# Rescheduled batch and feature rounds, split the row-buffer ring from the transposed ring, and overlapped the last quarter's first dense layer with its sums

A Trainium2 kernel in raw Bass, reviewed for correctness before it was run.

## The reference

~~~python
import numpy as np
import jax
import jax.numpy as jnp
def _softmax(x, axis=-1):
    return jax.nn.softmax(x, axis=axis)
def _gelu(x):
    return jax.nn.gelu(x, approximate=True)
def _silu(x):
    return jax.nn.silu(x)
def _sigmoid(x):
    return jax.nn.sigmoid(x)
def _layernorm(x, axis=-1, eps=1e-05):
    m = jnp.mean(x, axis=axis, keepdims=True)
    v = jnp.var(x, axis=axis, keepdims=True)
    return (x - m) / jnp.sqrt(v + eps)
def _scatter_add(tgt, idx, src, axis=0):
    return tgt.at[idx].add(src)
def _segment_sum(src, seg, n):
    return jax.ops.segment_sum(src, seg, n)
kernel_name = 'mk_dlrm_tower_d1_rec_r8_1a3c7e'
def setup_inputs(seed: int=0):
    np.random.seed(seed)
    _w = jnp.asarray
    def _rec_inputs():
        import jax
        import jax.numpy as jnp
        _tk = jax.random.key(seed)
        dense_ctx = jax.random.normal(jax.random.fold_in(_tk, 190), (1024, 16), jnp.float32)
        ids = jnp.stack([jax.random.randint(jax.random.fold_in(_tk, 200 + f), (1024,), 0, v, jnp.int32) for f, v in enumerate([12500, 1000, 1250, 12500, 1250, 1250, 125000, 1250, 1250, 1250, 1250, 1250, 1250, 125000, 12500, 1250, 125000, 1250, 1250, 1000, 12500, 12500, 12500, 1000, 1250, 1250, 12500, 1000, 1000, 1000, 1250, 1250])], axis=1)
        tbl_0 = 0.05 * jax.random.normal(jax.random.fold_in(_tk, 500 + 0), (12500, 64), jnp.float32)
        tbl_1 = 0.05 * jax.random.normal(jax.random.fold_in(_tk, 500 + 1), (1000, 64), jnp.float32)
        tbl_2 = 0.05 * jax.random.normal(jax.random.fold_in(_tk, 500 + 2), (1250, 64), jnp.float32)
        tbl_3 = 0.05 * jax.random.normal(jax.random.fold_in(_tk, 500 + 3), (12500, 64), jnp.float32)
        tbl_4 = 0.05 * jax.random.normal(jax.random.fold_in(_tk, 500 + 4), (1250, 64), jnp.float32)
        tbl_5 = 0.05 * jax.random.normal(jax.random.fold_in(_tk, 500 + 5), (1250, 64), jnp.float32)
        tbl_6 = 0.05 * jax.random.normal(jax.random.fold_in(_tk, 500 + 6), (125000, 64), jnp.float32)
        tbl_7 = 0.05 * jax.random.normal(jax.random.fold_in(_tk, 500 + 7), (1250, 64), jnp.float32)
        tbl_8 = 0.05 * jax.random.normal(jax.random.fold_in(_tk, 500 + 8), (1250, 64), jnp.float32)
        tbl_9 = 0.05 * jax.random.normal(jax.random.fold_in(_tk, 500 + 9), (1250, 64), jnp.float32)
        tbl_10 = 0.05 * jax.random.normal(jax.random.fold_in(_tk, 500 + 10), (1250, 64), jnp.float32)
        tbl_11 = 0.05 * jax.random.normal(jax.random.fold_in(_tk, 500 + 11), (1250, 64), jnp.float32)
        tbl_12 = 0.05 * jax.random.normal(jax.random.fold_in(_tk, 500 + 12), (1250, 64), jnp.float32)
        tbl_13 = 0.05 * jax.random.normal(jax.random.fold_in(_tk, 500 + 13), (125000, 64), jnp.float32)
        tbl_14 = 0.05 * jax.random.normal(jax.random.fold_in(_tk, 500 + 14), (12500, 64), jnp.float32)
        tbl_15 = 0.05 * jax.random.normal(jax.random.fold_in(_tk, 500 + 15), (1250, 64), jnp.float32)
        tbl_16 = 0.05 * jax.random.normal(jax.random.fold_in(_tk, 500 + 16), (125000, 64), jnp.float32)
        tbl_17 = 0.05 * jax.random.normal(jax.random.fold_in(_tk, 500 + 17), (1250, 64), jnp.float32)
        tbl_18 = 0.05 * jax.random.normal(jax.random.fold_in(_tk, 500 + 18), (1250, 64), jnp.float32)
        tbl_19 = 0.05 * jax.random.normal(jax.random.fold_in(_tk, 500 + 19), (1000, 64), jnp.float32)
        tbl_20 = 0.05 * jax.random.normal(jax.random.fold_in(_tk, 500 + 20), (12500, 64), jnp.float32)
        tbl_21 = 0.05 * jax.random.normal(jax.random.fold_in(_tk, 500 + 21), (12500, 64), jnp.float32)
        tbl_22 = 0.05 * jax.random.normal(jax.random.fold_in(_tk, 500 + 22), (12500, 64), jnp.float32)
        tbl_23 = 0.05 * jax.random.normal(jax.random.fold_in(_tk, 500 + 23), (1000, 64), jnp.float32)
        tbl_24 = 0.05 * jax.random.normal(jax.random.fold_in(_tk, 500 + 24), (1250, 64), jnp.float32)
        tbl_25 = 0.05 * jax.random.normal(jax.random.fold_in(_tk, 500 + 25), (1250, 64), jnp.float32)
        tbl_26 = 0.05 * jax.random.normal(jax.random.fold_in(_tk, 500 + 26), (12500, 64), jnp.float32)
        tbl_27 = 0.05 * jax.random.normal(jax.random.fold_in(_tk, 500 + 27), (1000, 64), jnp.float32)
        tbl_28 = 0.05 * jax.random.normal(jax.random.fold_in(_tk, 500 + 28), (1000, 64), jnp.float32)
        tbl_29 = 0.05 * jax.random.normal(jax.random.fold_in(_tk, 500 + 29), (1000, 64), jnp.float32)
        tbl_30 = 0.05 * jax.random.normal(jax.random.fold_in(_tk, 500 + 30), (1250, 64), jnp.float32)
        tbl_31 = 0.05 * jax.random.normal(jax.random.fold_in(_tk, 500 + 31), (1250, 64), jnp.float32)
        _rk = jax.random.fold_in(_tk, 7)
        W_top1 = 0.0441942 * jax.random.normal(jax.random.fold_in(_tk, 801), (512, 512), jnp.float32)
        W_top2 = 0.0441942 * jax.random.normal(jax.random.fold_in(_tk, 802), (512, 256), jnp.float32)
        W_top3 = 0.0625 * jax.random.normal(jax.random.fold_in(_tk, 803), (256, 1), jnp.float32)
        b_top1 = jnp.zeros((512,), jnp.float32)
        b_top2 = jnp.zeros((256,), jnp.float32)
        return (dense_ctx, ids, tbl_0, tbl_1, tbl_2, tbl_3, tbl_4, tbl_5, tbl_6, tbl_7, tbl_8, tbl_9, tbl_10, tbl_11, tbl_12, tbl_13, tbl_14, tbl_15, tbl_16, tbl_17, tbl_18, tbl_19, tbl_20, tbl_21, tbl_22, tbl_23, tbl_24, tbl_25, tbl_26, tbl_27, tbl_28, tbl_29, tbl_30, tbl_31, W_top1, b_top1, W_top2, b_top2, W_top3)
    dense_ctx, ids, tbl_0, tbl_1, tbl_2, tbl_3, tbl_4, tbl_5, tbl_6, tbl_7, tbl_8, tbl_9, tbl_10, tbl_11, tbl_12, tbl_13, tbl_14, tbl_15, tbl_16, tbl_17, tbl_18, tbl_19, tbl_20, tbl_21, tbl_22, tbl_23, tbl_24, tbl_25, tbl_26, tbl_27, tbl_28, tbl_29, tbl_30, tbl_31, W_top1, b_top1, W_top2, b_top2, W_top3 = _rec_inputs()
    def _L0_rec_setup():
        import jax, jax.numpy as jnp
        import numpy as np
        FIELDS = 32
        EMBED = 64
        PAIRS = FIELDS * (FIELDS - 1) // 2
        BATCH = 256
        key = jax.random.key(seed)
        k1, k2 = jax.random.split(key)
        x = jax.random.normal(k1, (BATCH, FIELDS, EMBED), dtype=jnp.float32)
        kernel = jax.random.normal(k2, (EMBED, PAIRS, EMBED), dtype=jnp.float32) * 0.05
        return {'x': x, 'kernel': kernel}
    _L0_rec_all = _L0_rec_setup()
    _L0_rec_in = {k: v for k, v in _L0_rec_all.items() if k in ('kernel',)}
    del _L0_rec_all
    return {'dense_ctx': dense_ctx, 'ids': ids, 'tbl_0': tbl_0, 'tbl_1': tbl_1, 'tbl_2': tbl_2, 'tbl_3': tbl_3, 'tbl_4': tbl_4, 'tbl_5': tbl_5, 'tbl_6': tbl_6, 'tbl_7': tbl_7, 'tbl_8': tbl_8, 'tbl_9': tbl_9, 'tbl_10': tbl_10, 'tbl_11': tbl_11, 'tbl_12': tbl_12, 'tbl_13': tbl_13, 'tbl_14': tbl_14, 'tbl_15': tbl_15, 'tbl_16': tbl_16, 'tbl_17': tbl_17, 'tbl_18': tbl_18, 'tbl_19': tbl_19, 'tbl_20': tbl_20, 'tbl_21': tbl_21, 'tbl_22': tbl_22, 'tbl_23': tbl_23, 'tbl_24': tbl_24, 'tbl_25': tbl_25, 'tbl_26': tbl_26, 'tbl_27': tbl_27, 'tbl_28': tbl_28, 'tbl_29': tbl_29, 'tbl_30': tbl_30, 'tbl_31': tbl_31, 'W_top1': W_top1, 'b_top1': b_top1, 'W_top2': W_top2, 'b_top2': b_top2, 'W_top3': W_top3, 'L0_rec_kernel': _L0_rec_in['kernel']}
def reference(dense_ctx, ids, tbl_0, tbl_1, tbl_2, tbl_3, tbl_4, tbl_5, tbl_6, tbl_7, tbl_8, tbl_9, tbl_10, tbl_11, tbl_12, tbl_13, tbl_14, tbl_15, tbl_16, tbl_17, tbl_18, tbl_19, tbl_20, tbl_21, tbl_22, tbl_23, tbl_24, tbl_25, tbl_26, tbl_27, tbl_28, tbl_29, tbl_30, tbl_31, W_top1, b_top1, W_top2, b_top2, W_top3, L0_rec_kernel):
    import jax
    import jax.numpy as jnp
    def _L0_rec_ref(x, kernel):
        import jax, jax.numpy as jnp
        import numpy as np
        FIELDS = 32
        EMBED = 64
        PAIRS = FIELDS * (FIELDS - 1) // 2
        BATCH = 256
        iu, ju = jnp.triu_indices(FIELDS, k=1)
        p = x[:, iu, :]
        q = x[:, ju, :]
        result = jnp.einsum('bpe,fpe,bpf->bp', p, kernel, q)
        return result
    e = jnp.stack([tbl_0[ids[:, 0]], tbl_1[ids[:, 1]], tbl_2[ids[:, 2]], tbl_3[ids[:, 3]], tbl_4[ids[:, 4]], tbl_5[ids[:, 5]], tbl_6[ids[:, 6]], tbl_7[ids[:, 7]], tbl_8[ids[:, 8]], tbl_9[ids[:, 9]], tbl_10[ids[:, 10]], tbl_11[ids[:, 11]], tbl_12[ids[:, 12]], tbl_13[ids[:, 13]], tbl_14[ids[:, 14]], tbl_15[ids[:, 15]], tbl_16[ids[:, 16]], tbl_17[ids[:, 17]], tbl_18[ids[:, 18]], tbl_19[ids[:, 19]], tbl_20[ids[:, 20]], tbl_21[ids[:, 21]], tbl_22[ids[:, 22]], tbl_23[ids[:, 23]], tbl_24[ids[:, 24]], tbl_25[ids[:, 25]], tbl_26[ids[:, 26]], tbl_27[ids[:, 27]], tbl_28[ids[:, 28]], tbl_29[ids[:, 29]], tbl_30[ids[:, 30]], tbl_31[ids[:, 31]]], axis=1)
    z = _L0_rec_ref(e, L0_rec_kernel)
    z = z.reshape(z.shape[0], -1)
    h = jnp.concatenate([z, dense_ctx], axis=1)
    h = jnp.maximum(h @ W_top1 + b_top1, 0.0)
    h = jnp.maximum(h @ W_top2 + b_top2, 0.0)
    y = h @ W_top3
    return y
_drawn_inputs = setup_inputs
def setup_inputs(seed=0):
    import zlib
    import numpy as np
    out = dict(_drawn_inputs(seed))
    spreads = {'b_top1': (0.0, 0.1), 'b_top2': (0.0, 0.1)}
    factors = {'tbl_0': 6.197,
     'tbl_1': 6.113,
     'tbl_2': 5.718,
     'tbl_3': 5.913,
     'tbl_4': 4.778,
     'tbl_5': 6.412,
     'tbl_6': 5.676,
     'tbl_7': 4.985,
     'tbl_8': 5.711,
     'tbl_9': 5.567,
     'tbl_10': 5.607,
     'tbl_11': 5.314,
     'tbl_12': 5.136,
     'tbl_13': 5.064,
     'tbl_14': 5.751,
     'tbl_15': 5.475,
     'tbl_16': 5.1,
     'tbl_17': 5.818,
     'tbl_18': 5.001,
     'tbl_19': 5.562,
     'tbl_20': 5.455,
     'tbl_21': 5.715,
     'tbl_22': 6.205,
     'tbl_23': 5.841,
     'tbl_24': 5.831,
     'tbl_25': 5.346,
     'tbl_26': 5.593,
     'tbl_27': 5.615,
     'tbl_28': 5.826,
     'tbl_29': 5.536,
     'tbl_30': 5.4,
     'tbl_31': 6.05}
    for name, (base, spread) in spreads.items():
        noise = np.random.default_rng([zlib.crc32(name.encode()), seed]).standard_normal(out[name].shape)
        drawn = base * np.exp(spread * noise) if base else spread * noise
        out[name] = jnp.asarray(drawn.astype(out[name].dtype))
    for name, factor in factors.items():
        out[name] = (out[name] * factor).astype(out[name].dtype)
    return out
~~~

## The kernel before

This version passed the check below.

~~~python
import concourse.bass as bass
from concourse import mybir
from contextlib import ExitStack
BATCH, FIELDS, EMBED, DENSE = 1024, 32, 64, 16
H1, H2 = 512, 256
P = 128
PAIRS = FIELDS * (FIELDS - 1) // 2
QUARTERS = 4
QB = BATCH // QUARTERS
BT = QB // P
PACKS = FIELDS // 2
GROUP = 4
GF = 2 * GROUP
W = 2 * QB
SLOTS = 24
TRING = 3
FRING = 8
ARING = 6
DRING = 2
BATCH_GROUPS = {k: (() if k < GROUP else (0,) if k < 3 * GROUP else (0, 1)) for k in range(PACKS)}
F_UNITS = [(k, tuple(range(m, min(m + 2, k)))) for k in range(1, PACKS)
           for m in range(0, k, 2) if m // GROUP not in BATCH_GROUPS[k]]
B_UNITS = [(k, j, t) for k in range(PACKS) for j in BATCH_GROUPS[k] for t in range(BT)]
B_BLOCKS = [(k, j) for k in range(PACKS) for j in BATCH_GROUPS[k]]
NF, NBU = len(F_UNITS), len(B_UNITS)
BURST = 4
ROUNDS = NF // BURST
LAST = QUARTERS * ROUNDS
COL, PACK_COL, _at = {}, [], 0
for _k in range(PACKS):
    PACK_COL.append(_at)
    for _f, _ms in F_UNITS:
        if _f == _k:
            for _m in _ms:
                COL[_k, _m] = slice(_at, _at + P)
                _at += P
            if len(_ms) == 1:
                COL[_k, _k] = slice(_at, _at + EMBED)
                _at += EMBED
    for _j in BATCH_GROUPS[_k]:
        COL[_k, "group", _j] = slice(_at, _at + GF * EMBED)
        _at += GF * EMBED
PACK_COL.append(_at)
KCOLS = _at
def burst_sums(r):
    sums = [(u, n) for u in range(r * BURST, (r + 1) * BURST) for n in range(2)]
    return sorted(sums, key=lambda un: un[1] == 1 and len(F_UNITS[un[0]][1]) == 1)
Z_SLOT = {un: (at % 4, 2 * r + at // 4) for r in range(ROUNDS) for at, un in enumerate(burst_sums(r))}
FREE = [Z_SLOT[u, 1] for u, (_, ms) in enumerate(F_UNITS) if len(ms) == 1]
FREE_GROUPS = sorted({g for g, _ in FREE})
def order():
    out = []
    for r in range(LAST + 1):
        q, at = divmod(r, ROUNDS)
        feature = [("F", q, at * BURST + n) for n in range(BURST)] if r < LAST else []
        q, at = divmod(r - 1, ROUNDS)
        batch = [("B", q, at * BURST + n) for n in range(BURST)] if r else []
        mixed = [x for n in range(BURST) for x in feature[n:n + 1] + batch[n:n + 1]]
        out.append(mixed)
    return out
ORDER = order()
COUNT = {unit: n + 1 for n, unit in enumerate(x for units in ORDER for x in units)}
QUARTER_DONE = [max(COUNT["F", q, NF - 1], COUNT["B", q, NBU - 1]) for q in range(QUARTERS)]
def on_vector(q, u):
    n = q * NBU + u
    return n % 3 == 0 or n >= QUARTERS * NBU - 6
VECTOR_UNITS = [(q, u) for q in range(QUARTERS) for u in range(NBU) if on_vector(q, u)]
SCALAR_UNITS = [(q, u) for q in range(QUARTERS) for u in range(NBU) if not on_vector(q, u)]
def pairs_due(r):
    q, at = divmod(r, ROUNDS)
    if r >= LAST:
        return []
    last = F_UNITS[at * BURST + BURST - 1][0] // 2
    first = F_UNITS[at * BURST - 1][0] // 2 + 1 if at else 0
    return [q * PACKS // 2 + j for j in range(first, last + 1)]
def before_sums(r):
    return pairs_due(r)[:1] if r > ROUNDS else []
def after_sums(r):
    return pairs_due(r)[len(before_sums(r)):]
TURN_ROUND, PIECE_ROUND = 2, 3
PIECES = 4
PIECE_BANKS = (2, 2, 2, 1)
PER_QUARTER = sum(PIECE_BANKS)
def piece_after(r):
    q, at = divmod(r, ROUNDS)
    return (q - 1, at - PIECE_ROUND) if q and r < LAST and 0 <= at - PIECE_ROUND < PIECES else None
def turned_after(r):
    q, at = divmod(r, ROUNDS)
    return q - 1 if q and r < LAST and at == TURN_ROUND else None
def piece_count(q, piece):
    return q * PER_QUARTER + sum(PIECE_BANKS[:piece + 1])
def prep_uses():
    out = [("pair", j) for j in pairs_due(0)]
    for r in range(LAST + 1):
        if turned_after(r) is not None:
            out.append(("turn", turned_after(r)))
        out += [("pair", j) for j in before_sums(r + 1) + after_sums(r + 1)]
    return out + [("turn", QUARTERS - 1)]
PREP_COUNT = {use: n + 1 for n, use in enumerate(prep_uses())}
def turns():
    out = []
    for r, units in enumerate(ORDER):
        out += units
        if piece_after(r):
            out.append(("piece",) + piece_after(r))
    return out + [("piece", QUARTERS - 1, piece) for piece in range(PIECES)]
TURNS = turns()
TURN_OF = {who: a for a, who in enumerate(TURNS)}
def build(nc, ids, tables, kmat, dense, w1, b1, w2, b2, w3, sel, sel_dense, ident, y):
    fp32, i32 = mybir.dt.float32, mybir.dt.int32
    ALU, ACT, AX = mybir.AluOpType, mybir.ActivationFunctionType, mybir.AxisListType
    ctx = ExitStack()
    with ctx:
        def sb(name, shape, dt=fp32):
            return ctx.enter_context(nc.sbuf_tensor(name, shape, dt))
        def sem(name):
            return ctx.enter_context(nc.semaphore(name))
        ids_sb = sb("ids_sb", [P, BATCH // P, FIELDS], i32)
        ident_sb = sb("ident_sb", [P, P])
        sel_sb = sb("sel_sb", [P, 62])
        sel_dense_sb = sb("sel_dense_sb", [P, QUARTERS, len(FREE_GROUPS), 32])
        w1_sb = sb("w1_sb", [P, 4, H1])
        w2_sb = sb("w2_sb", [P, H1 // P, H2])
        w3_sb = sb("w3_sb", [P, H2 // P])
        b1_sb = sb("b1_sb", [P, H1 // P])
        b2_sb = sb("b2_sb", [P, H2 // P])
        dense_sb = sb("dense_sb", [P, QB])
        k_sb = sb("k_sb", [P, KCOLS])
        raw = sb("raw", [P, SLOTS, BT, 2 * EMBED])
        xt = sb("xt", [P, SLOTS, QB])
        prod = sb("prod", [P, FRING, 4, QB])
        prod_a = sb("prod_a", [P, ARING, 2, GF, EMBED])
        prod_d = sb("prod_d", [P, DRING, 2, GF, EMBED])
        zb = sb("zb", [P, 2, BT, 2 * P])
        zt = sb("zt", [P, W])
        zbt = sb("zbt", [P, 2, QB])
        h1 = sb("h1", [P, H1 // P, QB])
        h2 = sb("h2", [P, H2 // P, QB])
        y_sb = sb("y_sb", [1, 2, QB])
        t_ps = ctx.enter_context(nc.psum_tensor("t_ps", [P, TRING, 4, QB], fp32))
        prep_ps = ctx.enter_context(nc.psum_tensor("prep_ps", [P, W], fp32))
        z_ps = ctx.enter_context(nc.psum_tensor("z_ps", [P, W], fp32))
        ids_in, ident_in, sel_in, weights_in = sem("ids_in"), sem("ident_in"), sem("sel_in"), sem("weights_in")
        k_in = [sem(f"k_in{k}") for k in range(PACKS)]
        gathered = [sem(f"gathered{s}") for s in range(SLOTS)]
        prep_done, prep_copied = sem("prep_done"), sem("prep_copied")
        t_done, prod_done, summed, z_copied = sem("t_done"), sem("prod_done"), sem("summed"), sem("z_copied")
        reduced_a, reduced_d = sem("reduced_a"), sem("reduced_d")
        layer_done, layer_copied = sem("layer_done"), sem("layer_copied")
        y_stored = [sem(f"y_stored{n}") for n in range(2)]
        block = ctx.enter_context(nc.Block())
        def slot_of(q, k):
            return (q * PACKS + k) % SLOTS
        def pair_copied(q, k):
            return PREP_COUNT["pair", (q * PACKS + k) // 2]
        @block.sync
        def _(sp):
            sp.dma_start(ids_sb[:], ids).then_inc(ids_in, 16)
            sp.dma_start(sel_sb[:], sel).then_inc(sel_in, 16)
            sp.dma_start(sel_dense_sb[:], sel_dense).then_inc(sel_in, 16)
            for k in range(1, PACKS):
                if k >= GROUP:
                    sp.wait_ge(prep_done, PREP_COUNT["pair", (k - GROUP) // 2])
                cols = slice(PACK_COL[k], PACK_COL[k + 1])
                sp.dma_start(k_sb[:, cols], kmat[:, cols]).then_inc(k_in[k], 16)
        @block.gpsimd
        def _(pool):
            pool.wait_ge(ids_in, 16)
            for p in range(QUARTERS * PACKS):
                q, k = divmod(p, PACKS)
                if p >= SLOTS:
                    before_q, before_k = divmod(p - SLOTS, PACKS)
                    pool.wait_ge(prep_done, pair_copied(before_q, before_k))
                    if before_k < 2 * GROUP:
                        pool.wait_ge(prod_done, COUNT["B", before_q, NBU - 1])
                for f in range(2):
                    for t in range(BT):
                        nc.gpsimd.indirect_dma_start(
                            raw[:, p % SLOTS, t, f * EMBED:(f + 1) * EMBED], None, tables[2 * k + f],
                            bass.IndirectOffsetOnAxis(ap=ids_sb[:, q * BT + t, 2 * k + f:2 * k + f + 1], axis=0),
                        ).then_inc(gathered[p % SLOTS], 16)
        @block.scalar
        def _(act):
            act.dma_start(ident_sb[:], ident).then_inc(ident_in, 16)
            act.dma_start(dense_sb[:], dense).then_inc(sel_in, 16)
            def load_weights():
                for dst, src in ((w1_sb, w1), (w2_sb, w2), (w3_sb, w3), (b1_sb, b1), (b2_sb, b2)):
                    act.dma_start(dst[:], src).then_inc(weights_in, 16)
            def copy_pair(j):
                act.wait_ge(prep_done, PREP_COUNT["pair", j])
                if 2 * j >= SLOTS:
                    act.wait_ge(prod_done, QUARTER_DONE[(2 * j - SLOTS) // PACKS])
                s = 2 * j % SLOTS
                nc.scalar.activation(xt[:, s:s + 2, :], prep_ps[:], ACT.Copy).then_inc(prep_copied, 1)
            def copy_turned(q):
                act.wait_ge(prep_done, PREP_COUNT["turn", q])
                if q:
                    act.wait_ge(layer_done, piece_count(q - 1, 1))
                nc.scalar.activation(zbt[:], prep_ps[:], ACT.Copy).then_inc(prep_copied, 1)
            def copy_z(q):
                act.wait_ge(summed, (q + 1) * ROUNDS)
                if q:
                    act.wait_ge(layer_done, piece_count(q - 1, 1))
                nc.scalar.activation(zt[:], z_ps[:], ACT.Copy).then_inc(z_copied, 1)
            def sum_along(q, u):
                own = SCALAR_UNITS.index((q, u)) % ARING
                act.wait_ge(prod_done, COUNT["B", q, u])
                if q >= 2 and u == 1:
                    act.wait_ge(prep_done, PREP_COUNT["turn", q - 2])
                k, j, t = B_UNITS[u]
                col = B_BLOCKS.index((k, j)) * 2 * GF
                for n in range(2):
                    for f in range(GF):
                        last = nc.scalar.activation(prod_a[:, own, n, f, :], prod_a[:, own, n, f, :], ACT.Copy,
                                                    accum_out=zb[:, q % 2, t, col + n * GF + f:col + n * GF + f + 1])
                last.then_inc(reduced_a, 1)
            def copy_layer(q, piece):
                slot = TURN_OF["piece", q, piece] % TRING
                if q == 0 and piece == 0:
                    act.wait_ge(weights_in, 80)
                for n in range(PIECE_BANKS[piece]):
                    act.wait_ge(layer_done, piece_count(q, piece) - PIECE_BANKS[piece] + n + 1)
                    if piece < 2:
                        m = 2 * piece + n
                        nc.scalar.activation(h1[:, m, :], t_ps[:, slot, 2 * n, :], ACT.Relu,
                                             bias=b1_sb[:, m:m + 1]).then_inc(layer_copied, 1)
                    elif piece == 2:
                        nc.scalar.activation(h2[:, n, :], t_ps[:, slot, 2 * n, :], ACT.Relu,
                                             bias=b2_sb[:, n:n + 1]).then_inc(layer_copied, 1)
                    else:
                        if q >= 2:
                            act.wait_ge(y_stored[q % 2], 16 * (q // 2))
                        nc.scalar.activation(y_sb[:, q % 2, :], t_ps[0:1, slot, 0, :],
                                             ACT.Copy).then_inc(layer_copied, 1)
                if piece == PIECES - 1:
                    act.wait_ge(layer_copied, piece_count(q, piece))
                    act.dma_start(y[:, q * QB:(q + 1) * QB], y_sb[:, q % 2, :]).then_inc(y_stored[q % 2], 16)
            for j in pairs_due(0):
                copy_pair(j)
            for r in range(LAST + 1):
                if piece_after(r):
                    copy_layer(*piece_after(r))
                if turned_after(r) is not None:
                    copy_turned(turned_after(r))
                for j in before_sums(r + 1):
                    copy_pair(j)
                if r and r % ROUNDS == 0:
                    copy_z(r // ROUNDS - 1)
                for j in after_sums(r + 1):
                    copy_pair(j)
                if r == ROUNDS // 2:
                    load_weights()
                for kind, q, u in ORDER[r]:
                    if kind == "B" and not on_vector(q, u):
                        sum_along(q, u)
            copy_turned(QUARTERS - 1)
            for piece in range(PIECES):
                copy_layer(QUARTERS - 1, piece)
            for n in range(2):
                act.wait_ge(y_stored[n], 16 * QUARTERS // 2)
        @block.vector
        def _(dve):
            def feature_multiply(q, u, r):
                k, ms = F_UNITS[u]
                slot, own = TURN_OF["F", q, u] % TRING, u % FRING
                here, before = slot_of(q, k), slot_of(q, k - 1)
                dve.wait_ge(prep_copied, pair_copied(q, k))
                if r >= 2 and u % BURST == 0:
                    dve.wait_ge(summed, r - 1)
                dve.wait_ge(t_done, COUNT["F", q, u])
                if len(ms) == 2:
                    nc.vector.tensor_tensor(prod[:, own], t_ps[:, slot],
                                            xt[:, here:here + 1, :].broadcast_to([P, 4, QB]),
                                            ALU.mult).then_inc(prod_done, 1)
                else:
                    nc.vector.tensor_tensor(prod[:, own, 0:4:2, :], t_ps[:, slot, 0:4:2, :],
                                            xt[:, here:here + 1, :].broadcast_to([P, 2, QB]), ALU.mult)
                    nc.vector.tensor_tensor(prod[EMBED:P, own, 1, :], t_ps[EMBED:P, slot, 1, :],
                                            xt[EMBED:P, before, :], ALU.mult)
                    nc.vector.tensor_tensor(prod[0:EMBED, own, 1, :], t_ps[0:EMBED, slot, 3, :],
                                            xt[0:EMBED, here, :], ALU.mult).then_inc(prod_done, 1)
            def batch_multiply(q, u):
                k, j, t = B_UNITS[u]
                slot, first = TURN_OF["B", q, u] % TRING, slot_of(q, GROUP * j)
                if on_vector(q, u):
                    n = VECTOR_UNITS.index((q, u))
                    out = prod_d[:, n % DRING]
                    if n >= DRING:
                        dve.wait_ge(reduced_d, n - DRING + 1)
                else:
                    n = SCALAR_UNITS.index((q, u))
                    out = prod_a[:, n % ARING]
                    if n >= ARING:
                        dve.wait_ge(reduced_a, n - ARING + 1)
                dve.wait_ge(t_done, COUNT["B", q, u])
                nc.vector.tensor_tensor(
                    out.rearrange("p n (g c) f -> p n g (c f)", g=GROUP),
                    t_ps[:, slot].rearrange("p (n h) (g w) -> p n (h g) w", n=2, w=2 * EMBED),
                    raw[:, first:first + GROUP, t, :].unsqueeze(1).broadcast_to([P, 2, GROUP, 2 * EMBED]),
                    ALU.mult).then_inc(prod_done, 1)
            def sum_along(q, u):
                n = VECTOR_UNITS.index((q, u))
                k, j, t = B_UNITS[u]
                col = B_BLOCKS.index((k, j)) * 2 * GF
                dve.wait_ge(prod_done, COUNT["B", q, u])
                if q >= 2 and n and VECTOR_UNITS[n - 1][0] < q:
                    dve.wait_ge(prep_done, PREP_COUNT["turn", q - 2])
                nc.vector.tensor_reduce(zb[:, q % 2, t, col:col + 2 * GF],
                                        prod_d[:, n % DRING].rearrange("p n c f -> p (n c) f"),
                                        AX.X, ALU.add).then_inc(reduced_d, 1)
            waiting = None
            for r in range(LAST + 1):
                for kind, q, u in ORDER[r]:
                    if kind == "F":
                        feature_multiply(q, u, r)
                    else:
                        batch_multiply(q, u)
                    if waiting:
                        sum_along(*waiting)
                    waiting = (q, u) if kind == "B" and on_vector(q, u) else None
            if waiting:
                sum_along(*waiting)
        @block.tensor
        def _(pe):
            def take_turn(a):
                if a >= TRING:
                    who = TURNS[a - TRING]
                    if who[0] == "piece":
                        pe.wait_ge(layer_copied, piece_count(*who[1:]))
                    else:
                        pe.wait_ge(prod_done, COUNT[who])
                return a % TRING
            def feature_transform(q, u):
                k, ms = F_UNITS[u]
                slot = take_turn(TURN_OF["F", q, u])
                pe.wait_ge(prep_copied, pair_copied(q, ms[-1] if len(ms) == 2 else k))
                if q == 0:
                    pe.wait_ge(k_in[k], 16)
                for i, m in enumerate(ms):
                    cols, x = COL[k, m], slot_of(q, m)
                    nc.tensor.matmul(t_ps[:, slot, i, :], k_sb[0:EMBED, cols], xt[0:EMBED, x, :], start=True, stop=True)
                    last = nc.tensor.matmul(t_ps[:, slot, 2 + i, :], k_sb[EMBED:P, cols], xt[EMBED:P, x, :],
                                            start=True, stop=True)
                if len(ms) == 1:
                    cols, xa, xb = COL[k, k], slot_of(q, k - 1), slot_of(q, k)
                    nc.tensor.matmul(t_ps[EMBED:P, slot, 1, :], k_sb[0:EMBED, cols], xt[0:EMBED, xa, :],
                                     start=True, stop=True)
                    last = nc.tensor.matmul(t_ps[0:EMBED, slot, 3, :], k_sb[EMBED:P, cols], xt[EMBED:P, xb, :],
                                            start=True, stop=True)
                last.then_inc(t_done, 1)
            def batch_transform(q, u):
                k, j, t = B_UNITS[u]
                slot = take_turn(TURN_OF["B", q, u])
                pe.wait_ge(prep_copied, pair_copied(q, k))
                if q == 0:
                    pe.wait_ge(k_in[k], 16)
                cols, x = COL[k, "group", j], slot_of(q, k)
                nc.tensor.matmul(t_ps[:, slot, 0:2, :], xt[0:EMBED, x, t * P:(t + 1) * P], k_sb[0:EMBED, cols],
                                 start=True, stop=True)
                nc.tensor.matmul(t_ps[:, slot, 2:4, :], xt[EMBED:P, x, t * P:(t + 1) * P], k_sb[EMBED:P, cols],
                                 start=True, stop=True).then_inc(t_done, 1)
            def transpose_pair(j):
                q, k = divmod(2 * j, PACKS)
                if PREP_COUNT["pair", j] > 1:
                    pe.wait_ge(prep_copied, PREP_COUNT["pair", j] - 1)
                for p in (2 * j, 2 * j + 1):
                    pe.wait_ge(gathered[p % SLOTS], 32 * BT * (p // SLOTS + 1))
                    for t in range(BT):
                        at = (p % 2 * BT + t) * P
                        last = nc.tensor.transpose(prep_ps[:, at:at + P], raw[:, p % SLOTS, t, :], ident_sb[:])
                last.then_inc(prep_done, 1)
            def turn_sums(q):
                pe.wait_ge(prep_copied, PREP_COUNT["turn", q] - 1)
                pe.wait_ge(reduced_a, sum(x[0] <= q for x in SCALAR_UNITS))
                pe.wait_ge(reduced_d, sum(x[0] <= q for x in VECTOR_UNITS))
                for c in range(2):
                    for t in range(BT):
                        at = c * QB + t * P
                        last = nc.tensor.transpose(prep_ps[:, at:at + P], zb[:, q % 2, t, c * P:(c + 1) * P], ident_sb[:])
                last.then_inc(prep_done, 1)
            def feature_sums(r):
                q, at = divmod(r, ROUNDS)
                pe.wait_ge(prod_done, COUNT["F", q, at * BURST + BURST - 1])
                if at == 0 and q:
                    pe.wait_ge(z_copied, q)
                for u, n in burst_sums(at):
                    group, pos = Z_SLOT[u, n]
                    rows, weights = slice(32 * group, 32 * group + 32), sel_sb[:, 30 - 2 * pos:62 - 2 * pos]
                    own = u % FRING
                    if n == 0 or len(F_UNITS[u][1]) == 2:
                        last = nc.tensor.matmul(z_ps[rows, :], weights, prod[:, own, 2 * n:2 * n + 2, :],
                                                start=(pos == 0), stop=(pos == 15 and group not in FREE_GROUPS))
                    else:
                        last = nc.tensor.matmul(z_ps[rows, 0:QB], weights, prod[:, own, 2, :], start=False, stop=False)
                if at == ROUNDS - 1:
                    for n, group in enumerate(FREE_GROUPS):
                        last = nc.tensor.matmul(z_ps[32 * group:32 * group + 32, QB:W], sel_dense_sb[:, q, n, :],
                                                dense_sb[:], start=False, stop=True)
                last.then_inc(summed, 1)
            def layer(q, piece):
                slot = take_turn(TURN_OF["piece", q, piece])
                if piece == 0:
                    pe.wait_ge(z_copied, q + 1)
                    pe.wait_ge(prep_copied, PREP_COUNT["turn", q])
                    if q == 0:
                        pe.wait_ge(weights_in, 80)
                if piece < 2:
                    for n in range(2):
                        m = 2 * piece + n
                        for t in range(4):
                            z = zt[:, t * QB:(t + 1) * QB] if t < 2 else zbt[:, t - 2, :]
                            last = nc.tensor.matmul(t_ps[:, slot, 2 * n, :], w1_sb[:, t, m * P:(m + 1) * P], z,
                                                    start=(t == 0), stop=(t == 3))
                        last.then_inc(layer_done, 1)
                elif piece == 2:
                    for n in range(2):
                        for t in range(H1 // P):
                            if n == 0:
                                pe.wait_ge(layer_copied, q * PER_QUARTER + t + 1)
                            last = nc.tensor.matmul(t_ps[:, slot, 2 * n, :], w2_sb[:, t, n * P:(n + 1) * P], h1[:, t, :],
                                                    start=(t == 0), stop=(t == H1 // P - 1))
                        last.then_inc(layer_done, 1)
                else:
                    for t in range(H2 // P):
                        pe.wait_ge(layer_copied, q * PER_QUARTER + H1 // P + t + 1)
                        last = nc.tensor.matmul(t_ps[0:1, slot, 0, :], w3_sb[:, t:t + 1], h2[:, t, :],
                                                start=(t == 0), stop=(t == H2 // P - 1))
                    last.then_inc(layer_done, 1)
            pe.wait_ge(ident_in, 16)
            for j in pairs_due(0):
                transpose_pair(j)
            pe.wait_ge(sel_in, 48)
            for r in range(LAST + 1):
                for kind, q, u in ORDER[r]:
                    if kind == "F":
                        feature_transform(q, u)
                    else:
                        batch_transform(q, u)
                if piece_after(r):
                    layer(*piece_after(r))
                if turned_after(r) is not None:
                    turn_sums(turned_after(r))
                for j in before_sums(r + 1):
                    transpose_pair(j)
                if r:
                    feature_sums(r - 1)
                for j in after_sums(r + 1):
                    transpose_pair(j)
            turn_sums(QUARTERS - 1)
            for piece in range(PIECES):
                layer(QUARTERS - 1, piece)
def kernel(dense_ctx, ids, W_top1, b_top1, W_top2, b_top2, W_top3, L0_rec_kernel, **tables):
    import numpy as np
    import concourse.bacc as bacc
    from concourse.bass_utils import run_bass_kernel_spmd
    def pair(i, j):
        return i * (2 * FIELDS - 1 - i) // 2 + (j - i - 1)
    k_epf = np.ascontiguousarray(np.asarray(L0_rec_kernel).transpose(2, 1, 0))
    w1 = np.asarray(W_top1)
    kmat = np.zeros((P, KCOLS), k_epf.dtype)
    w1_rows = np.zeros((4, P, H1), w1.dtype)
    sel = np.zeros((P, 62), np.float32)
    sel[:EMBED, 30] = 1
    sel[EMBED:, 31] = 1
    sel_dense = np.zeros((P, QUARTERS, len(FREE_GROUPS), 32), np.float32)
    for u, (k, ms) in enumerate(F_UNITS):
        for n in range(2):
            group, pos = Z_SLOT[u, n]
            row = 32 * group + 2 * pos
            for i, m in enumerate(ms):
                begin = COL[k, m].start
                for c in range(2):
                    p = pair(2 * m + n, 2 * k + c)
                    kmat[n * EMBED:(n + 1) * EMBED, begin + c * EMBED:begin + (c + 1) * EMBED] = k_epf[:, p]
                    w1_rows[i, row + c] = w1[p]
            if len(ms) == 1 and n == 0:
                above, within = pair(2 * k - 2, 2 * k - 1), pair(2 * k, 2 * k + 1)
                kmat[:EMBED, COL[k, k]] = k_epf[:, above]
                kmat[EMBED:, COL[k, k]] = k_epf[:, within].T
                w1_rows[1, row] = w1[within]
                w1_rows[1, row + 1] = w1[above]
    for at, (k, j) in enumerate(B_BLOCKS):
        begin = COL[k, "group", j].start
        for n in range(2):
            for f in range(GF):
                p = pair(GF * j + f, 2 * k + n)
                kmat[n * EMBED:(n + 1) * EMBED, begin + f * EMBED:begin + (f + 1) * EMBED] = k_epf[:, p].T
                tile, row = divmod(at * 2 * GF + n * GF + f, P)
                w1_rows[2 + tile, row] = w1[p]
    for d in range(DENSE):
        group, pos = FREE[d // 2]
        for q in range(QUARTERS):
            sel_dense[32 * q + d, q, FREE_GROUPS.index(group), 2 * pos + d % 2] = 1
        w1_rows[1, 32 * group + 2 * pos + d % 2] = w1[PAIRS + d]
    dense = np.zeros((P, QB), np.asarray(dense_ctx).dtype)
    for q in range(QUARTERS):
        dense[32 * q:32 * q + DENSE] = np.asarray(dense_ctx)[q * QB:(q + 1) * QB].T
    def tiles(a):
        a = np.asarray(a)
        return np.ascontiguousarray(a.reshape(-1, P, a.shape[1]).transpose(1, 0, 2))
    arrays = {
        "ids": np.ascontiguousarray(np.asarray(ids).reshape(BATCH // P, P, FIELDS).transpose(1, 0, 2)),
        "kmat": kmat,
        "dense": dense,
        "w1": np.ascontiguousarray(w1_rows.transpose(1, 0, 2)),
        "b1": np.ascontiguousarray(np.asarray(b_top1).reshape(-1, P).T),
        "w2": tiles(W_top2),
        "b2": np.ascontiguousarray(np.asarray(b_top2).reshape(-1, P).T),
        "w3": np.ascontiguousarray(np.asarray(W_top3).reshape(-1, P).T),
        "sel": sel,
        "sel_dense": sel_dense,
        "ident": np.eye(P, dtype=np.float32),
    }
    for f in range(FIELDS):
        arrays[f"tbl_{f}"] = np.ascontiguousarray(tables[f"tbl_{f}"])
    nc = bacc.Bacc("TRN2", target_bir_lowering=False, num_devices=1)
    aps = {n: nc.dram_tensor(n, a.shape, mybir.dt.from_np(a.dtype), kind="ExternalInput").ap()
           for n, a in arrays.items()}
    y = nc.dram_tensor("y", (1, BATCH), mybir.dt.float32, kind="ExternalOutput").ap()
    build(nc, tables=[aps.pop(f"tbl_{f}") for f in range(FIELDS)], y=y, **aps)
    r = run_bass_kernel_spmd(nc, [arrays], core_ids=[0])
    return r.results[0]["y"].reshape(BATCH, 1)
~~~

## The change

The change removes the trailing extra round by spreading the last quarter's batch units over its own seven rounds, and places batch units ahead of feature units in each round. Gathered rows get their own slot map: packs 0–7, which the batch multiplies re-read, are double-buffered per quarter, and packs 8–15 are freed as soon as they are transposed. The batch sums are turned in two halves, and the first dense layer's contraction is reordered so that in the last quarter most of it runs before the final half is ready. The vector/scalar split of the reductions is rebalanced.

~~~diff
--- before.py
+++ after.py
@@ -11,9 +11,11 @@
 PACKS = FIELDS // 2
 GROUP = 4
 GF = 2 * GROUP
 W = 2 * QB
-SLOTS = 24
+XRING = 24
+HELD = 2 * GROUP
+SLOTS = PACKS + HELD
 TRING = 3
 FRING = 8
 ARING = 6
 DRING = 2
@@ -47,56 +49,59 @@
     return sorted(sums, key=lambda un: un[1] == 1 and len(F_UNITS[un[0]][1]) == 1)
 Z_SLOT = {un: (at % 4, 2 * r + at // 4) for r in range(ROUNDS) for at, un in enumerate(burst_sums(r))}
 FREE = [Z_SLOT[u, 1] for u, (_, ms) in enumerate(F_UNITS) if len(ms) == 1]
 FREE_GROUPS = sorted({g for g, _ in FREE})
+B_ALL = [("B", q, u) for q in range(QUARTERS) for u in range(NBU)]
+B_BEGIN = [BURST * max(0, r - 1) for r in range(LAST - ROUNDS + 2)]
+B_BEGIN += [B_BEGIN[-1] + -(-NBU * n // (ROUNDS - 1)) for n in range(1, ROUNDS)]
 def order():
     out = []
-    for r in range(LAST + 1):
+    for r in range(LAST):
         q, at = divmod(r, ROUNDS)
-        feature = [("F", q, at * BURST + n) for n in range(BURST)] if r < LAST else []
-        q, at = divmod(r - 1, ROUNDS)
-        batch = [("B", q, at * BURST + n) for n in range(BURST)] if r else []
-        mixed = [x for n in range(BURST) for x in feature[n:n + 1] + batch[n:n + 1]]
-        out.append(mixed)
+        feature = [("F", q, at * BURST + n) for n in range(BURST)]
+        batch = B_ALL[B_BEGIN[r]:B_BEGIN[r + 1]]
+        out.append(batch + feature)
     return out
 ORDER = order()
 COUNT = {unit: n + 1 for n, unit in enumerate(x for units in ORDER for x in units)}
 QUARTER_DONE = [max(COUNT["F", q, NF - 1], COUNT["B", q, NBU - 1]) for q in range(QUARTERS)]
 def on_vector(q, u):
     n = q * NBU + u
-    return n % 3 == 0 or n >= QUARTERS * NBU - 6
+    return n % 5 in (0, 2) or n >= QUARTERS * NBU - 3
 VECTOR_UNITS = [(q, u) for q in range(QUARTERS) for u in range(NBU) if on_vector(q, u)]
 SCALAR_UNITS = [(q, u) for q in range(QUARTERS) for u in range(NBU) if not on_vector(q, u)]
+def packs_of(unit):
+    kind, q, u = unit
+    k, ms = F_UNITS[u] if kind == "F" else (B_UNITS[u][0], ())
+    return [q * PACKS + x for x in ms + (k,)]
+FIRST_USE = {}
+for _r, _units in enumerate(ORDER):
+    for _x in _units:
+        for _p in packs_of(_x):
+            FIRST_USE.setdefault(_p // 2, _r)
 def pairs_due(r):
-    q, at = divmod(r, ROUNDS)
-    if r >= LAST:
-        return []
-    last = F_UNITS[at * BURST + BURST - 1][0] // 2
-    first = F_UNITS[at * BURST - 1][0] // 2 + 1 if at else 0
-    return [q * PACKS // 2 + j for j in range(first, last + 1)]
+    return [j for j in sorted(FIRST_USE) if FIRST_USE[j] - (j >= PACKS) == r]
 def before_sums(r):
     return pairs_due(r)[:1] if r > ROUNDS else []
 def after_sums(r):
     return pairs_due(r)[len(before_sums(r)):]
-TURN_ROUND, PIECE_ROUND = 2, 3
+TURN_ROUNDS, PIECE_ROUND = (ROUNDS - 1, ROUNDS + 2), 3
 PIECES = 4
 PIECE_BANKS = (2, 2, 2, 1)
 PER_QUARTER = sum(PIECE_BANKS)
 def piece_after(r):
     q, at = divmod(r, ROUNDS)
-    return (q - 1, at - PIECE_ROUND) if q and r < LAST and 0 <= at - PIECE_ROUND < PIECES else None
-def turned_after(r):
-    q, at = divmod(r, ROUNDS)
-    return q - 1 if q and r < LAST and at == TURN_ROUND else None
+    return (q - 1, at - PIECE_ROUND) if q and 0 <= at - PIECE_ROUND < PIECES else None
+def turns_after(r):
+    return [(q, c) for q in range(QUARTERS) for c in range(2) if q * ROUNDS + TURN_ROUNDS[c] == r]
 def piece_count(q, piece):
     return q * PER_QUARTER + sum(PIECE_BANKS[:piece + 1])
 def prep_uses():
     out = [("pair", j) for j in pairs_due(0)]
-    for r in range(LAST + 1):
-        if turned_after(r) is not None:
-            out.append(("turn", turned_after(r)))
+    for r in range(LAST):
+        out += [("turn",) + x for x in turns_after(r)]
         out += [("pair", j) for j in before_sums(r + 1) + after_sums(r + 1)]
-    return out + [("turn", QUARTERS - 1)]
+    return out + [("turn", QUARTERS - 1, 1)]
 PREP_COUNT = {use: n + 1 for n, use in enumerate(prep_uses())}
 def turns():
     out = []
     for r, units in enumerate(ORDER):
@@ -126,9 +131,9 @@
         b2_sb = sb("b2_sb", [P, H2 // P])
         dense_sb = sb("dense_sb", [P, QB])
         k_sb = sb("k_sb", [P, KCOLS])
         raw = sb("raw", [P, SLOTS, BT, 2 * EMBED])
-        xt = sb("xt", [P, SLOTS, QB])
+        xt = sb("xt", [P, XRING, QB])
         prod = sb("prod", [P, FRING, 4, QB])
         prod_a = sb("prod_a", [P, ARING, 2, GF, EMBED])
         prod_d = sb("prod_d", [P, DRING, 2, GF, EMBED])
         zb = sb("zb", [P, 2, BT, 2 * P])
@@ -149,9 +154,13 @@
         layer_done, layer_copied = sem("layer_done"), sem("layer_copied")
         y_stored = [sem(f"y_stored{n}") for n in range(2)]
         block = ctx.enter_context(nc.Block())
         def slot_of(q, k):
-            return (q * PACKS + k) % SLOTS
+            return (q * PACKS + k) % XRING
+        def raw_slot(q, k):
+            return q % 2 * HELD + k if k < HELD else HELD + k
+        def raw_landed(q, k):
+            return 32 * BT * ((q // 2 if k < HELD else q) + 1)
         def pair_copied(q, k):
             return PREP_COUNT["pair", (q * PACKS + k) // 2]
         @block.sync
         def _(sp):
@@ -167,19 +176,18 @@
         def _(pool):
             pool.wait_ge(ids_in, 16)
             for p in range(QUARTERS * PACKS):
                 q, k = divmod(p, PACKS)
-                if p >= SLOTS:
-                    before_q, before_k = divmod(p - SLOTS, PACKS)
-                    pool.wait_ge(prep_done, pair_copied(before_q, before_k))
-                    if before_k < 2 * GROUP:
-                        pool.wait_ge(prod_done, COUNT["B", before_q, NBU - 1])
+                if k < HELD and q >= 2:
+                    pool.wait_ge(prod_done, COUNT["B", q - 2, NBU - 1])
+                if k >= HELD and q:
+                    pool.wait_ge(prep_done, pair_copied(q - 1, k))
                 for f in range(2):
                     for t in range(BT):
                         nc.gpsimd.indirect_dma_start(
-                            raw[:, p % SLOTS, t, f * EMBED:(f + 1) * EMBED], None, tables[2 * k + f],
+                            raw[:, raw_slot(q, k), t, f * EMBED:(f + 1) * EMBED], None, tables[2 * k + f],
                             bass.IndirectOffsetOnAxis(ap=ids_sb[:, q * BT + t, 2 * k + f:2 * k + f + 1], axis=0),
-                        ).then_inc(gathered[p % SLOTS], 16)
+                        ).then_inc(gathered[raw_slot(q, k)], 16)
         @block.scalar
         def _(act):
             act.dma_start(ident_sb[:], ident).then_inc(ident_in, 16)
             act.dma_start(dense_sb[:], dense).then_inc(sel_in, 16)
@@ -187,17 +195,17 @@
                 for dst, src in ((w1_sb, w1), (w2_sb, w2), (w3_sb, w3), (b1_sb, b1), (b2_sb, b2)):
                     act.dma_start(dst[:], src).then_inc(weights_in, 16)
             def copy_pair(j):
                 act.wait_ge(prep_done, PREP_COUNT["pair", j])
-                if 2 * j >= SLOTS:
-                    act.wait_ge(prod_done, QUARTER_DONE[(2 * j - SLOTS) // PACKS])
-                s = 2 * j % SLOTS
+                if 2 * j >= XRING:
+                    act.wait_ge(prod_done, QUARTER_DONE[(2 * j - XRING) // PACKS])
+                s = 2 * j % XRING
                 nc.scalar.activation(xt[:, s:s + 2, :], prep_ps[:], ACT.Copy).then_inc(prep_copied, 1)
-            def copy_turned(q):
-                act.wait_ge(prep_done, PREP_COUNT["turn", q])
+            def copy_turned(q, c):
+                act.wait_ge(prep_done, PREP_COUNT["turn", q, c])
                 if q:
                     act.wait_ge(layer_done, piece_count(q - 1, 1))
-                nc.scalar.activation(zbt[:], prep_ps[:], ACT.Copy).then_inc(prep_copied, 1)
+                nc.scalar.activation(zbt[:, c, :], prep_ps[:, 0:QB], ACT.Copy).then_inc(prep_copied, 1)
             def copy_z(q):
                 act.wait_ge(summed, (q + 1) * ROUNDS)
                 if q:
                     act.wait_ge(layer_done, piece_count(q - 1, 1))
@@ -205,9 +213,9 @@
             def sum_along(q, u):
                 own = SCALAR_UNITS.index((q, u)) % ARING
                 act.wait_ge(prod_done, COUNT["B", q, u])
                 if q >= 2 and u == 1:
-                    act.wait_ge(prep_done, PREP_COUNT["turn", q - 2])
+                    act.wait_ge(prep_done, PREP_COUNT["turn", q - 2, 1])
                 k, j, t = B_UNITS[u]
                 col = B_BLOCKS.index((k, j)) * 2 * GF
                 for n in range(2):
                     for f in range(GF):
@@ -236,13 +244,13 @@
                     act.wait_ge(layer_copied, piece_count(q, piece))
                     act.dma_start(y[:, q * QB:(q + 1) * QB], y_sb[:, q % 2, :]).then_inc(y_stored[q % 2], 16)
             for j in pairs_due(0):
                 copy_pair(j)
-            for r in range(LAST + 1):
+            for r in range(LAST):
                 if piece_after(r):
                     copy_layer(*piece_after(r))
-                if turned_after(r) is not None:
-                    copy_turned(turned_after(r))
+                for q, c in turns_after(r):
+                    copy_turned(q, c)
                 for j in before_sums(r + 1):
                     copy_pair(j)
                 if r and r % ROUNDS == 0:
                     copy_z(r // ROUNDS - 1)
@@ -252,9 +260,10 @@
                     load_weights()
                 for kind, q, u in ORDER[r]:
                     if kind == "B" and not on_vector(q, u):
                         sum_along(q, u)
-            copy_turned(QUARTERS - 1)
+            copy_z(QUARTERS - 1)
+            copy_turned(QUARTERS - 1, 1)
             for piece in range(PIECES):
                 copy_layer(QUARTERS - 1, piece)
             for n in range(2):
                 act.wait_ge(y_stored[n], 16 * QUARTERS // 2)
@@ -280,9 +289,9 @@
                     nc.vector.tensor_tensor(prod[0:EMBED, own, 1, :], t_ps[0:EMBED, slot, 3, :],
                                             xt[0:EMBED, here, :], ALU.mult).then_inc(prod_done, 1)
             def batch_multiply(q, u):
                 k, j, t = B_UNITS[u]
-                slot, first = TURN_OF["B", q, u] % TRING, slot_of(q, GROUP * j)
+                slot, first = TURN_OF["B", q, u] % TRING, raw_slot(q, GROUP * j)
                 if on_vector(q, u):
                     n = VECTOR_UNITS.index((q, u))
                     out = prod_d[:, n % DRING]
                     if n >= DRING:
@@ -303,14 +312,14 @@
                 k, j, t = B_UNITS[u]
                 col = B_BLOCKS.index((k, j)) * 2 * GF
                 dve.wait_ge(prod_done, COUNT["B", q, u])
                 if q >= 2 and n and VECTOR_UNITS[n - 1][0] < q:
-                    dve.wait_ge(prep_done, PREP_COUNT["turn", q - 2])
+                    dve.wait_ge(prep_done, PREP_COUNT["turn", q - 2, 1])
                 nc.vector.tensor_reduce(zb[:, q % 2, t, col:col + 2 * GF],
                                         prod_d[:, n % DRING].rearrange("p n c f -> p (n c) f"),
                                         AX.X, ALU.add).then_inc(reduced_d, 1)
             waiting = None
-            for r in range(LAST + 1):
+            for r in range(LAST):
                 for kind, q, u in ORDER[r]:
                     if kind == "F":
                         feature_multiply(q, u, r)
                     else:
@@ -362,22 +371,21 @@
             def transpose_pair(j):
                 q, k = divmod(2 * j, PACKS)
                 if PREP_COUNT["pair", j] > 1:
                     pe.wait_ge(prep_copied, PREP_COUNT["pair", j] - 1)
-                for p in (2 * j, 2 * j + 1):
-                    pe.wait_ge(gathered[p % SLOTS], 32 * BT * (p // SLOTS + 1))
+                for n in range(2):
+                    pe.wait_ge(gathered[raw_slot(q, k + n)], raw_landed(q, k + n))
                     for t in range(BT):
-                        at = (p % 2 * BT + t) * P
-                        last = nc.tensor.transpose(prep_ps[:, at:at + P], raw[:, p % SLOTS, t, :], ident_sb[:])
+                        at = (n * BT + t) * P
+                        last = nc.tensor.transpose(prep_ps[:, at:at + P], raw[:, raw_slot(q, k + n), t, :], ident_sb[:])
                 last.then_inc(prep_done, 1)
-            def turn_sums(q):
-                pe.wait_ge(prep_copied, PREP_COUNT["turn", q] - 1)
-                pe.wait_ge(reduced_a, sum(x[0] <= q for x in SCALAR_UNITS))
-                pe.wait_ge(reduced_d, sum(x[0] <= q for x in VECTOR_UNITS))
-                for c in range(2):
-                    for t in range(BT):
-                        at = c * QB + t * P
-                        last = nc.tensor.transpose(prep_ps[:, at:at + P], zb[:, q % 2, t, c * P:(c + 1) * P], ident_sb[:])
+            def turn_sums(q, c):
+                last = (q, (c + 1) * NBU // 2 - 1)
+                pe.wait_ge(prep_copied, PREP_COUNT["turn", q, c] - 1)
+                pe.wait_ge(reduced_a, sum(x <= last for x in SCALAR_UNITS))
+                pe.wait_ge(reduced_d, sum(x <= last for x in VECTOR_UNITS))
+                for t in range(BT):
+                    last = nc.tensor.transpose(prep_ps[:, t * P:(t + 1) * P], zb[:, q % 2, t, c * P:(c + 1) * P], ident_sb[:])
                 last.then_inc(prep_done, 1)
             def feature_sums(r):
                 q, at = divmod(r, ROUNDS)
                 pe.wait_ge(prod_done, COUNT["F", q, at * BURST + BURST - 1])
@@ -396,22 +404,40 @@
                     for n, group in enumerate(FREE_GROUPS):
                         last = nc.tensor.matmul(z_ps[32 * group:32 * group + 32, QB:W], sel_dense_sb[:, q, n, :],
                                                 dense_sb[:], start=False, stop=True)
                 last.then_inc(summed, 1)
+            def z_part(q, m, part):
+                slot, n = TURN_OF["piece", q, m // 2] % TRING, m % 2
+                z = zbt[:, part // 3, :] if part % 3 == 0 else zt[:, (part - 1) * QB:part * QB]
+                return nc.tensor.matmul(t_ps[:, slot, 2 * n, :], w1_sb[:, part, m * P:(m + 1) * P], z,
+                                        start=(part == 0), stop=(part == 3))
+            def last_layers(q):
+                for piece in range(2):
+                    take_turn(TURN_OF["piece", q, piece])
+                pe.wait_ge(prep_copied, PREP_COUNT["turn", q, 0])
+                for m in range(H1 // P):
+                    z_part(q, m, 0)
+                pe.wait_ge(z_copied, q + 1)
+                for part in (1, 2):
+                    for m in range(H1 // P):
+                        z_part(q, m, part)
+                turn_sums(q, 1)
+                pe.wait_ge(prep_copied, PREP_COUNT["turn", q, 1])
+                for m in range(H1 // P):
+                    z_part(q, m, 3).then_inc(layer_done, 1)
+                for piece in range(2, PIECES):
+                    layer(q, piece)
             def layer(q, piece):
                 slot = take_turn(TURN_OF["piece", q, piece])
                 if piece == 0:
                     pe.wait_ge(z_copied, q + 1)
-                    pe.wait_ge(prep_copied, PREP_COUNT["turn", q])
+                    pe.wait_ge(prep_copied, PREP_COUNT["turn", q, 1])
                     if q == 0:
                         pe.wait_ge(weights_in, 80)
                 if piece < 2:
-                    for n in range(2):
-                        m = 2 * piece + n
-                        for t in range(4):
-                            z = zt[:, t * QB:(t + 1) * QB] if t < 2 else zbt[:, t - 2, :]
-                            last = nc.tensor.matmul(t_ps[:, slot, 2 * n, :], w1_sb[:, t, m * P:(m + 1) * P], z,
-                                                    start=(t == 0), stop=(t == 3))
+                    for m in (2 * piece, 2 * piece + 1):
+                        for part in range(4):
+                            last = z_part(q, m, part)
                         last.then_inc(layer_done, 1)
                 elif piece == 2:
                     for n in range(2):
                         for t in range(H1 // P):
@@ -429,27 +455,26 @@
             pe.wait_ge(ident_in, 16)
             for j in pairs_due(0):
                 transpose_pair(j)
             pe.wait_ge(sel_in, 48)
-            for r in range(LAST + 1):
+            for r in range(LAST):
                 for kind, q, u in ORDER[r]:
                     if kind == "F":
                         feature_transform(q, u)
                     else:
                         batch_transform(q, u)
                 if piece_after(r):
                     layer(*piece_after(r))
-                if turned_after(r) is not None:
-                    turn_sums(turned_after(r))
+                for q, c in turns_after(r):
+                    turn_sums(q, c)
                 for j in before_sums(r + 1):
                     transpose_pair(j)
                 if r:
                     feature_sums(r - 1)
                 for j in after_sums(r + 1):
                     transpose_pair(j)
-            turn_sums(QUARTERS - 1)
-            for piece in range(PIECES):
-                layer(QUARTERS - 1, piece)
+            feature_sums(LAST - 1)
+            last_layers(QUARTERS - 1)
 def kernel(dense_ctx, ids, W_top1, b_top1, W_top2, b_top2, W_top3, L0_rec_kernel, **tables):
     import numpy as np
     import concourse.bacc as bacc
     from concourse.bass_utils import run_bass_kernel_spmd
@@ -471,28 +496,28 @@
                 begin = COL[k, m].start
                 for c in range(2):
                     p = pair(2 * m + n, 2 * k + c)
                     kmat[n * EMBED:(n + 1) * EMBED, begin + c * EMBED:begin + (c + 1) * EMBED] = k_epf[:, p]
-                    w1_rows[i, row + c] = w1[p]
+                    w1_rows[1 + i, row + c] = w1[p]
             if len(ms) == 1 and n == 0:
                 above, within = pair(2 * k - 2, 2 * k - 1), pair(2 * k, 2 * k + 1)
                 kmat[:EMBED, COL[k, k]] = k_epf[:, above]
                 kmat[EMBED:, COL[k, k]] = k_epf[:, within].T
-                w1_rows[1, row] = w1[within]
-                w1_rows[1, row + 1] = w1[above]
+                w1_rows[2, row] = w1[within]
+                w1_rows[2, row + 1] = w1[above]
     for at, (k, j) in enumerate(B_BLOCKS):
         begin = COL[k, "group", j].start
         for n in range(2):
             for f in range(GF):
                 p = pair(GF * j + f, 2 * k + n)
                 kmat[n * EMBED:(n + 1) * EMBED, begin + f * EMBED:begin + (f + 1) * EMBED] = k_epf[:, p].T
                 tile, row = divmod(at * 2 * GF + n * GF + f, P)
-                w1_rows[2 + tile, row] = w1[p]
+                w1_rows[3 * tile, row] = w1[p]
     for d in range(DENSE):
         group, pos = FREE[d // 2]
         for q in range(QUARTERS):
             sel_dense[32 * q + d, q, FREE_GROUPS.index(group), 2 * pos + d % 2] = 1
-        w1_rows[1, 32 * group + 2 * pos + d % 2] = w1[PAIRS + d]
+        w1_rows[2, 32 * group + 2 * pos + d % 2] = w1[PAIRS + d]
     dense = np.zeros((P, QB), np.asarray(dense_ctx).dtype)
     for q in range(QUARTERS):
         dense[32 * q:32 * q + DENSE] = np.asarray(dense_ctx)[q * QB:(q + 1) * QB].T
     def tiles(a):
~~~

## The check

The check is the build for the chip, then a run in the instruction-level simulator with its race detector on. The run must end, and the outputs must be finite and agree with the reference within bounds. The ways it can end:

A. it passes
B. a data race: two accesses to the same memory (SBUF, PSUM or DRAM) that nothing orders, a PSUM bank conflict among them
C. a semaphore race: a wait that different increments can meet, or an increment or clear that is not ordered with a wait and can change what the wait sees
D. deadlock or hang: instructions wait on each other for ever, whether the build finds the cycle, the simulator stops, or the run times out
E. NaN or inf turns up in an output or on the way
F. wrong values: finite, but they differ from the reference by more than the check allows
G. a read of memory that was never written or still holds another tile's data, or an access out of bounds
H. the build refuses the kernel: no space, an operand or instruction that the hardware rules do not allow, or a check of the builder such as low-precision accumulation
I. the chip stops the program with an error

## The review, before the run

**Schedule.** `B_BEGIN` has 26 + 7 = 33 entries, ending 96, 101, 106, 110, 115, 119, 124, 128. All 128 batch units therefore appear once in 32 rounds. PE, DVE and ACT all walk `ORDER`, so `COUNT` matches the increments of `t_done` and `prod_done`.

**Pair order.** `FIRST_USE` gives due rounds 0,0,1,1,2,3,5,6 for quarter 0 and 8..14 for quarter 1. Pairs 16–31 come one round early: 15,15,16,16,17,18,20,21, then 23,23,24,24,25,26,27,29. The sequence never decreases, so a wait on `pair_copied` also covers earlier pairs. Quarter 3's pack 12 is now used in round 28 and pair 30 is due in 27. `prep_uses`, PE and ACT list turns, `before_sums` and `after_sums` in the same order. `("turn", 3, 1)` comes last in all three.

**`raw`.** Slots 0–15 hold packs 0–7 by quarter parity, and 16–23 hold packs 8–15. `batch_multiply` reads only groups 0 and 1, so a high slot needs only `prep_done` of `pair_copied(q - 1, k)`. A low slot waits for `COUNT["B", q - 2, NBU - 1]`, which is or comes after the last multiply that reads it. Four gathers give 64 per use and `raw_landed` counts q//2+1 or q+1 uses. No new gather is issued before the previous total was consumed.

**`xt`.** Pair j replaces pair j−12 behind `QUARTER_DONE`. The tight cases are pairs 20 and 28, copied in ACT iterations 16 and 24 before that round's ACT sums. They need the batch units of rounds 16 and 24. Each of those rounds holds two scalar units against `ARING = 6`, so DVE finishes without ACT's current sums. The five-unit rounds hold three scalar units at most. No cycle forms.

**`prod_d`.** With `DRING = 2`, units 125, 126 and 127 are consecutive vector units. Unit 127 waits for 125's reduction, which is issued after 126's multiply. This closes.

**`zb`.** The ACT guard `if q >= 2 and u == 1` is now dead: n = 65 and n = 97 are vector units. The order still holds, because ACT ran `copy_turned(q - 2, 1)` in iterations 10 and 18, behind the same `prep_done` value. Sums into those buffers start in rounds 17 and 25. DVE has its own wait at its first unit of the quarter. Half c covers blocks 8c..8c+7, whose last unit is 16(c+1)−1, exactly `(c + 1) * NBU // 2 - 1`. Sums still running write the other 128 columns.

**`zbt`, `zt`.** Both wait for `piece_count(q - 1, 1)`, after all first-layer reads of the previous quarter. The copy shapes `zbt[:, c, :]` and `prep_ps[:, 0:QB]` agree.

**Contraction layout.** Parts 0 and 3 read `zbt` halves 0 and 1; parts 1 and 2 read `zt` halves. The host moved the rows to match: `1 + i`, `2` for within/above and dense, and `3 * tile`.

**`last_layers`.** This place deserves the least trust. Four accumulation groups are open together, in two slots times two banks: `t_ps[:, slot, 2 * n, :]` is one 2 KiB bank per m. The Trainium skill's PSUM page says a starting matmul clears written-bits only within its own bank and quadrants, so the groups do not disturb each other. The interposed transposes use `prep_ps`.

Pieces 0, 1 and 2 wait for F29, F30 and F31; piece 3 waits for piece 0's copies. ACT runs `copy_z(3)` after the round-31 sums, and it needs `summed` 32 from `feature_sums(LAST - 1)`, which PE issues first. PE then waits `z_copied` 4, turns half 1 after 75 scalar and 53 vector reductions, and ACT copies it. `layer_done` still gains four, so later counts hold.

**Space and numerics.** Buffer sizes are unchanged (24 slots each). fp32 summation order changes only slightly.

Chances: A 88%, B 3%, C 1%, D 3%, E 0.5%, F 2.5%, G 1%, H 0.5%, I 0.5%.
Forecast: A

## The result

The version passed the check. It also gave the right result on a Trainium2 chip.

## Why

The check passed and the chip result was right. The orderings below come from reading the code; no run with a wait removed is shown.

**Gathered rows.** `raw` has 16 slots for packs 0–7 of two quarters and 8 slots for packs 8–15.
- A low slot is refilled behind `pool.wait_ge(prod_done, COUNT["B", q - 2, NBU - 1])`. That covers the last multiply reading it. It also covers the transposes, because that multiply waited on `t_done` from PE, which had issued them earlier.
- A high slot needs only `pool.wait_ge(prep_done, pair_copied(q - 1, k))`, since batch groups are only 0 and 1.
- DVE reads `raw` without waiting on `gathered`. The order runs through PE: `transpose_pair` waits on it before the transform that raises `t_done`.
- Had `first` stayed `slot_of(q, GROUP * j)`, quarter 1 would have started at slot 16, among the high packs (not run).

**Transposed rows.** Pairs 20 and 28 are the tight reuses. ACT copies pair 20 in iteration 16 after `prod_done` reaches 128, which includes that round's four batch units.
- In code order on ACT, this copy precedes the round's `sum_along` calls. Units 61 and 63 are the scalar ones.
- With `ARING = 6`, DVE can multiply both without those sums, so the wait is met. Round 24 also holds two scalar units, 93 and 94.
- With `ARING = 1`, the kernel would already stop in round 1. DVE's multiply of unit 3 would wait for ACT's sum of unit 1, which ACT places after `copy_pair(4)`. That copy waits for transposes that PE issues after feature unit 6, whose turn waits for unit 3's multiply: a deadlock (not run).

**Vector reductions.** Units 125, 126 and 127 are adjacent vector units. The multiply of 127 waits for the reduction of 125, which DVE issues right after the multiply of 126. `DRING = 2` is just enough. With one buffer, the multiply of 126 would wait for a reduction placed after it on the same engine (not run).

**Batch sums.** Half 0 needs units 0–15 and half 1 units 16–31. The bound `(c + 1) * NBU // 2 - 1` gives 15 and 31, and the halves occupy separate 128-column ranges of `zb`.
- The ACT guard `q >= 2 and u == 1` never fires, because units 65 and 97 are on DVE. ACT has already waited for the same `prep_done` value in `copy_turned(q - 2, 1)`, in iterations 10 and 18. Its writes to those buffers begin in rounds 17 and 25.
- `prep_uses` lists turns and pairs in PE's and ACT's order, so each use of the single `prep_ps` bank waits for the copy before it.

**The last quarter's first layer.** Four sums stay open while other PE work runs. Each slot spans two banks, and `t_ps[:, slot, 2 * n, :]` places each of the four values of `m` in its own bank.
- The Trainium skill's PSUM page says a starting matmul clears the written-bits of its bank and quadrants. No open group is hit, and the transposes go to `prep_ps`. With index `n` instead, two groups would share a bank: on the chip, by that page, the second start would clear the first's bits, and its next part would overwrite instead of add (not run).
- PE issues `feature_sums(LAST - 1)` before waiting for `z_copied`, so `copy_z` can finish. `zbt` half 1 is copied before part 3 reads it.

**Layout.** Parts 0 and 3 read `zbt`; parts 1 and 2 read `zt`. The host uses `3 * tile`, `1 + i`, and row set 2 for within/above pairs and dense. One store left at its old index would give finite, wrong values (not run).

The evidence does not settle how much slack each wait has, whether some are redundant beyond the one named, how close the values came to the bounds, or whether the change is faster.

## On a chip

The Trainium skill's PSUM page says that the PSUM written-bits left by whatever ran earlier on the core persist across kernels. In the code, every accumulation opens with a starting matmul (`start=(pos == 0)` for `z_ps`, `start=(part == 0)` for the first dense layer, `start=(t == 0)` for the later ones), and the reported chip run was right. Nothing shown covers repeated chip runs or other timings.

## The review in hindsight

The forecast was right. Two steps decided it. One was the count for the tight reuse, "Each of those rounds holds two scalar units against `ARING = 6`", which closes the most likely deadlock. The other was the bank check in `last_layers`, "is one 2 KiB bank per m", which closes the most likely wrong sum. Finding that the ACT guard is dead and then finding the earlier wait on ACT was also sound, since a dead guard could have been taken for a race.

One argument was shorter than it should have been. For a low slot the review names "the last multiply that reads it", but PE transposes read the slot too, and DVE reads it with no wait on `gathered`. Both are ordered through PE and `t_done`. The conclusion stands, but that chain should have been written out.

## What to carry to other kernels

When one ring is split into two with different lifetimes, list every reader of each part, direct and through another engine, and check that the refill wait covers each of them. When a modulus that assigns work to engines changes, recheck guards tied to a particular unit, and count adjacent units against the ring depth. When PSUM accumulations are left open across other work, place each one in a bank by number before trusting it. When a contraction is reordered, match every host-side row store to the new operand order.
